# A change to a kernel

A Trainium2 kernel in raw Bass. Each change is traced through the code before it is run; then its result is given, and at the end why.

## The inputs

The reference program's inputs, by name, type and shape:

~~~text
x: float32 [3125, 256]
src: int32 [50000]
dst: int32 [50000]
L0_gnn_W: float32 [256, 256]
L0_gnn_att_src: float32 [4, 64]
L0_gnn_att_dst: float32 [4, 64]
L0_gnn_bias: float32 [256]
L0_mix_Wqkv: float32 [768, 256]
L0_mix_bqkv: float32 [768]
L0_mix_Wproj: float32 [256, 256]
L0_mix_bproj: float32 [256]
L0_mix_temperature: float32 [1, 8, 1, 1]
L0_ffn_Wg: float32 [8, 256]
L0_ffn_bg: float32 [8]
L0_ffn_W1: float32 [8, 1024, 256]
L0_ffn_b1: float32 [8, 1024]
L0_ffn_W2: float32 [8, 256, 1024]
L0_ffn_b2: float32 [8, 256]
~~~

## The kernel

This version passes the check below. Parts that the changes do not touch are left out, as marked.

~~~python
from contextlib import ExitStack, contextmanager
import concourse.bass as bass
from concourse import mybir
F32 = mybir.dt.float32
I32 = mybir.dt.int32
U32 = mybir.dt.uint32
BF16 = mybir.dt.bfloat16
U8 = mybir.dt.uint8
ALU = mybir.AluOpType
ACT = mybir.ActivationFunctionType
X = mybir.AxisListType.X
ds = bass.ds
P = 128
N = 3125
D = 256
# ... lines 16 to 18 left out
NE, HID = 8, 1024
NT = -(-N // P)
TAIL = N - (NT - 1) * P
NP = NT * P
# ... lines 23 to 29 left out
NBK = -(-NP // BW)
# ... lines 31 to 49 left out
TOPK = 2
JB = 4
NJ = (TOPK * N + NE * (P - 1)) // P
NJ += NJ % 2
# ... lines 54 to 64 left out
        if self.i is None:
            self.n += 1
            return self.n
        self.k += 1
        return self.i * self.per + (self.n + self.k)
    @contextmanager
    def loop(self, first, end, per):
        self.n -= first * per
        with self.eng.Fori(first, end) as i:
            self.i, self.per, self.k = i, per, 0
            yield i
            assert self.k == per, (self.k, per)
        self.i = None
        self.n += end * per
def skewed(loop, n, w, parts):
    far = max(lag for _, lag in parts)
    def turn(i, q):
        for part, lag in parts:
            d = (q - lag) // w
            if isinstance(i, int):
                t = i * w + q - lag
                if 0 <= t < n:
                    part(t, t % w, t // w)
            else:
                part(i * w + (q - lag), (q - lag) % w, i + d if d else i)
    first, end = -(-(far + w) // w), n // w
    for i in range(first):
        for q in range(w):
            turn(i, q)
    with loop(first, end) as i:
        for q in range(w):
            turn(i, q)
    for i in range(end, -(-(n + far) // w)):
        for q in range(w):
            turn(i, q)
def gps_layer(nc, x, src, dst, wcat, wgt, att_src, att_dst, gbias, bqkv, wpt, bproj, temp,
              wg, bg, w12, b1, b2, out):
    ctx = ExitStack()
    def sb(name, shape, dt=F32):
        return ctx.enter_context(nc.sbuf_tensor(name, shape, dt))
    def sem(name):
        return ctx.enter_context(nc.semaphore(name))
    def dram(name, shape, dt=F32):
        return nc.dram_tensor(name, shape, dt, kind="Internal").ap()
    def ap(t, off, pairs):
        return bass.AP(t.tensor, t.offset + off, pairs)
    def rows(t, n, w, off=0):
        return ap(t, off, [[0, n], [1, w]])
    with ctx:
        XW = 6
        XC = -(-NT // XW)
        LW = 5
        LC = NT // LW
        assert LC * LW == NT
        h_d = dram("h_d", [NP, D])
        lo_d = dram("lo_d", [EP * P], BF16)
        hi_d = dram("hi_d", [EP * P], U8)
        sc_d = dram("sc_d", [P, GH * EP])
        src_d = dram("src_d", [NG, GE], I32)
        dst_d = dram("dst_d", [NG, GE], I32)
        max_d = dram("max_d", [NG, GE * (GH + 1)])
# ... lines 126 to 132 stand in the diff
        res = sb("res", [P, NT, D])
        acc = sb("acc", [P, NT * ACOL])
        identf = sb("identf", [P, P])
        onesf = sb("onesf", [P, P])
        lower = sb("lower", [P, P])
        blocks = sb("blocks", [P, P])
        iota_f = sb("iota_f", [P, P])
        iota_p = sb("iota_p", [P, 1])
        nas = sb("nas", [P, NT, AH])
        small = sb("small", [P, 612])
        A = arena[:, :]
        G = arena[:, AW:AW + GW]
        C = acc[:, :]
        S = small[:, :]
        def view(base, off, words, pat=None, **kw):
            v = base[:, off:off + words]
            return v.rearrange(pat, **kw) if pat else v
        AP0 = KD * NP
        W0 = AP0 + 11008
        RG0 = W0 + 2304
        OH0 = RG0 + NBUF * SB * TE * ACOL
        WM0 = OH0 + OB * SB * TE * P
        DL0 = WM0 + NS * TE * AH
        G20 = DL0 + 2560
        assert G20 + 388 <= AW + GW, G20
        qT = view(A, 0, KD * NP, "p (g n) -> p g n", g=KD)
        xT = view(A, 0, KD * NP, "p (k n) -> p k n", k=KD)
        XB = 4
        HB = 4
        HX = D + AH
        wh_s = view(C, 0, KD * HX, "p (k n) -> p k n", k=KD)
        wgt_s = view(C, 528, KD * D, "p (k n) -> p k n", k=KD)
        xn = [view(C, 1040 + u * D, D) for u in range(XB)]
        below = view(C, 2064, EP)
        wq_s = view(A, W0, KD * 3 * D, "p (k n) -> p k n", k=KD)
        bqk_s = view(A, W0 + 1536, 2 * D)
        bv_s = view(A, W0 + 2048, D)
        HF = QC * SQ * MD
        EW = 2 * MD + 1 + SQ
        phi = [view(A, AP0 + g * HF, HF, "p (h f) -> p h f", h=QC) for g in range(KD)]
        XE = 3
        ext = [view(A, AP0 + 4096 + u * MH * EW, MH * EW, "p (h c) -> p h c", h=MH) for u in range(XE)]
        o = AP0 + 4096 + XE * MH * EW
        VB = 4
        vb = [view(A, o + u * D, D) for u in range(VB)]
        o += VB * D
        qk = [view(A, o + u * 512, 512, "p (h c) -> p h c", c=MD) for u in range(2)]
        qksq = view(A, o + 1024, 512, "p (h c) -> p h c", c=MD)
        qn = [view(A, o + 1536 + u * D, D, "p (h c) -> p h c", c=MD) for u in range(2)]
        o += 2048
        dv = view(A, o, NS * TE * GH, "p (m h) -> p m h", h=GH)
        assert o + NS * TE * GH <= W0, o
        zsq = [view(A, AP0 + u * QC * BW, QC * BW, "p (h n) -> p h n", h=QC) for u in range(2)]
        o = AP0 + 2 * QC * BW
        ftc = [view(A, AP0 + g * 512, 512) for g in range(KD)]
        lcb = view(A, AP0 + 1024, 4 * P)
        tq, rbc = ([view(A, o + (2 * q + u) * BW, BW) for u in range(2)] for q in range(2))
        o += 4 * BW
        z16 = view(A, o, BW)
        o += BW
        yT = [view(A, o + u * KD * BW, KD * BW, "p (g n) -> p g n", g=KD) for u in range(2)]
        o += 2 * KD * BW
# ... lines 195 to 222 left out
        assert KD * NP % W1P == 0 and (RG0 - KD * NP) % W1P == 0 and (WEND - RG0) % W1P == 0
# ... lines 224 to 265 left out
        zrow = view(A, OH0, D)
# ... lines 267 to 329 left out
        def width(b):
            return min(BW, NP - b * BW)
# ... lines 332 to 431 left out
        s_zero = sem("token_slots_cleared")
# ... lines 433 to 445 left out
        s_fy = sem("expert_results_added")
        s_res = sem("rows_stored")
# ... lines 448 to 513 left out
        zf = view(tables, o2 + 8 * NT, NJ)
        pidx = view(tables, o2 + 8 * NT + NJ, NJ).bitcast(I32)
        pprob = view(tables, o2 + 8 * NT + 2 * NJ, NJ)
        assert o2 + 8 * NT + 3 * NJ <= 2 * NS * TE
# ... lines 518 to 530 left out
        resf = res[:, :, :].rearrange("p t c -> p (t c)")
        slotv = [resf[:, k * NT * 2 * NJ:(k + 1) * NT * 2 * NJ].rearrange("p (t v j) -> p t v j", t=NT, v=2) for k in range(2)]
# ... lines 533 to 535 left out
        EO = 512 + JB * D
        w1c = [view(C, EO + u * KD * HH, KD * HH, "p (k n) -> p k n", k=KD) for u in range(2)]
        hT = [view(C, EO + 2048 + u * HID, HID, "p (c n) -> p c n", c=HC) for u in range(2)]
        ys = [view(C, EO + 4096 + u * D, D) for u in range(2)]
# ... lines 540 to 550 left out
        def own_rows(c, g):
            return hall[:, g, c * LW * P:(c + 1) * LW * P].rearrange("p (t c) -> p t c", t=LW)
# ... lines 553 to 555 left out
        ot = out[0:(NT - 1) * P, :].rearrange("(t p) c -> p t c", p=P)
        block = ctx.enter_context(nc.Block())
        @block.sync
        def _(sp):
            for c in range(XC - 1):
                a, b = c * XW, (c + 1) * XW
                sp.dma_start(res[:, a:b, :], xt[:, a:b, :]).then_inc(s_x[c], 16)
            sp.wait_ge(s_const, 1)
            sp.dma_start(res[0:TAIL, NT - 1, :], x[(NT - 1) * P:N, :]).then_inc(s_x[XC - 1], 16)
            full = E // EP
            def load_edges(t, v, done):
                for a, b in ((0, full - full % 16), (full - full % 16, full)):
                    sp.dma_start(v[a:b, :], t[a * EP:b * EP].rearrange("(p e) -> p e", e=EP)).then_inc(done, 16)
                sp.dma_start(v[full:full + 1, 0:E - full * EP],
                             t[full * EP:E].rearrange("(a e) -> a e", a=1)).then_inc(done, 16)
            sp.wait_ge(s_epad, 1)
            load_edges(src, src_i, s_esrc)
            sp.wait_ge(s_epad, 2)
            load_edges(dst, dsc_i, s_edst_l)
            sp.dma_start(wh_s[:, :, 0:D], wcat[:, :, 0:D]).then_inc(s_wh, 16)
            sp.dma_start(wq_s, wcat[:, :, D:]).then_inc(s_w, 16)
            sp.dma_start(bqk_s, rows(bqkv, P, 2 * D)).then_inc(s_w, 16)
            sp.dma_start(bv_s, rows(bqkv, P, D, 2 * D)).then_inc(s_w, 16)
            sp.dma_start(tempb, rows(temp, P, MH)).then_inc(s_w, 16)
            def store_scores(q):
                sp.wait_ge(s_fe, q + 1)
                for c in range(JB):
                    sp.dma_start(ap(sc_d, (c * NQ + q * FP) * GH * EP, [[EP, NQ], [1, EP]]),
                                 fst[q % 2][c * NQ:(c + 1) * NQ, :]).then_inc(s_scd, 16)
            sp.wait_ge(s_prep, 1)
            for c in range(JB):
                for t, v in ((lo_d, lo_b), (hi_d, hi_b)):
                    sp.dma_start(ap(t, c * EP, [[JB * EP, NQ], [1, EP]]), v[c * NQ:(c + 1) * NQ, :]).then_inc(s_lod, 16)
            sp.wait_ge(s_esrc, 48)
            sp.dma_start(src_d.rearrange("g w -> (g w)").rearrange("(p e) -> p e", e=EP), src_i).then_inc(s_edst, 16)
            sp.wait_ge(s_edst_l, 48)
            sp.dma_start(dst_d.rearrange("g w -> (g w)").rearrange("(p e) -> p e", e=EP), dsc_i).then_inc(s_edst, 16)
            def load_parts(m):
                u = m % LB
                if m >= LB:
                    sp.wait_ge(s_fq, 2 * (m - LB + 1))
                sp.dma_start(lob[u], rows(lo_d, P, NM, m * NM)).then_inc(s_lol[u], 16)
                sp.dma_start(hib[u][0:NHI, :], rows(hi_d, NHI, NM, m * NM)).then_inc(s_lol[u], 16)
            for t in range(NT):
                if t == PART0:
                    sp.wait_ge(s_lod, 16 * 2 * JB)
                if t >= PART0 and (t - PART0) % 2 == 0 and (t - PART0) // 2 < LB:
                    load_parts((t - PART0) // 2)
                sp.wait_ge(s_hrow, t + 1)
                sp.dma_start(h_d[t * P:(t + 1) * P, :], hrow[t % HB][:, 0:D]).then_inc(s_hst[t % HB], 16)
            for m in range(LB, NQ // 2):
                load_parts(m)
                if m == 7:
                    sp.wait_ge(s_slf, 1)
                    for u in range(2):
                        sp.dma_start(dl_d[u * P:(u + 1) * P, :], fdlb[:, u, :]).then_inc(s_dlst, 16)
                if m % 4 == 2 and m > 2:
                    store_scores(m // 4 - 1)
            def load_locals(m):
                if m >= DB:
                    sp.wait_ge(s_dpu, m - DB + 1)
                d = dl_d[m * LS:(m + 1) * LS, :]
                sp.dma_start(dlb[m % DB], bass.AP(d.tensor, d.offset, [[0, P], [1, LS * GE]])).then_inc(s_dl[m % DB], 16)
            sp.wait_ge(s_dlst, 32)
            load_locals(0)
            load_locals(1)
            store_scores(3)
            for u in range(HB):
                sp.wait_ge(s_hst[u], 16 * ((NT + HB - 1 - u) // HB))
            sp.wait_ge(s_sided, 7)
            sp.wait_ge(s_scd, 16 * 4 * JB)
            sp.dma_start(sco.rearrange("p h e -> p (h e)"), sc_d).then_inc(s_scl, 16)
# ... lines 628 to 634 stand in the diff
            sp.dma_start(wg_s, wg).then_inc(s_gw, 16)
            sp.dma_start(b1_s[:, :], b1).then_inc(s_w2, 16)
            for u in range(HB):
                sp.wait_ge(s_hst[u], 16 * ((NT + HB - 1 - u) // HB))
            for b in range(NBK):
                sp.wait_ge(s_tq, KD * (b + 1))
                sp.wait_ge(s_y, KD * (b + 1))
                for g in range(KD):
                    n = width(b) // P
                    sp.dma_start(hall[:, g, b * BW:b * BW + width(b)].rearrange("p (t c) -> p t c", t=n),
                                 ap(h_d, b * BW * D + g * P, [[D, P], [P * D, n], [1, P]])).then_inc(s_hl, 16)
            def load_weights(a, z, parts):
                n = (z - a) // parts
                for i in range(parts):
                    q = slice(a + i * n, a + (i + 1) * n)
                    sp.dma_start(arena[:, q], w12[:, q]).then_inc(s_w1, 16)
            sp.wait_ge(s_mor, NT)
            load_weights(KD * NP, RG0, W1P)
            sp.wait_ge(s_accd, NS)
            load_weights(RG0, WEND, W1P)
            def store_normalized(c):
                sp.wait_ge(s_xn2, (c + 1) * LW)
                sp.dma_start(xn_d[c * LW * P:(c + 1) * LW * P, :].rearrange("(t p) c -> p t c", p=P),
# ... lines 658 to 674 stand in the diff
            st = Steps(pool, g_step)
            pool.memset(res[:, NT - 1, :], 0.0).then_inc(s_const, 1)
            pool.memset(att_s, 0.0).then_inc(s_att, 1)
            pool.memset(identf[:, :], 0.0)
            st(pool.memset(onesf[:, :], 1.0))
            pool.affine_select(out=identf[:, :], in_=identf[:, :], compare_op=ALU.not_equal, fill=1.0,
                               base=0, pattern=[[-1, P]], channel_multiplier=1).then_inc(s_const, 1)
            pool.affine_select(out=lower[:, :], in_=onesf[:, :], compare_op=ALU.is_ge, fill=0.0,
                               base=-1, pattern=[[1, P]], channel_multiplier=-1).then_inc(s_const, 1)
            pool.iota(iota_f[:, :], pattern=[[1, P]], base=0, channel_multiplier=0,
                      allow_small_or_imprecise_dtypes=True).then_inc(s_const, 1)
            pool.iota(iota_p[:, :], pattern=[[0, 1]], base=0, channel_multiplier=1,
                      allow_small_or_imprecise_dtypes=True).then_inc(s_const, 1)
            pool.wait_ge(s_const, 5)
            for s in range(QC):
                q = slice(s * MD, (s + 1) * MD)
                st(pool.iota(pd0[q].rearrange("p (c r i) -> p c r i", c=NQC, r=QC),
                             pattern=[[0, NQC], [0, QC], [1, MD]], base=0, channel_multiplier=-1,
                             allow_small_or_imprecise_dtypes=True))
                st(pool.iota(pd1[q].rearrange("p (c r i) -> p c r i", c=NQC, r=QC),
                             pattern=[[QC, NQC], [1, QC], [1, MD]], base=0, channel_multiplier=-1,
                             allow_small_or_imprecise_dtypes=True))
                pool.iota(pde[q], pattern=[[1, MD]], base=0, channel_multiplier=-1,
                          allow_small_or_imprecise_dtypes=True).then_inc(s_pair, 1)
                pool.wait_ge(s_pair, s + 1)
            pool.wait_ge(s_slot, 1)
            pool.wait_ge(s_edst, 32)
            for u in range(2):
                idx = bass.IndirectOffsetOnAxis(gs_i[:, u:u + 1], 0)
                pool.indirect_dma_start(sl_src[:, u, :], None, src_d, idx).then_inc(s_slg, 16)
                pool.indirect_dma_start(sl_dst[:, u, :], None, dst_d, idx).then_inc(s_slg, 16)
            pool.wait_ge(s_w, 16 * 6)
            pool.wait_ge(s_xn, NT)
            st(pool.tensor_tensor(bres_s, bres_s, bres2, ALU.add))
            for t in range(NT):
                pool.tensor_tensor(res[:, t, :], res[:, t, :], bres_s, ALU.add).then_inc(s_bias, 1)
            for u in range(HB):
                pool.wait_ge(s_hst[u], 16 * ((NT + HB - 1 - u) // HB))
            pool.wait_ge(s_scd, 16 * 4 * JB)
            pool.wait_ge(s_sided, 7)
            def gather(b):
                u = b % NBUF
                if b >= NBUF:
                    pool.wait_ge(s_agg, SB * (b - NBUF + 1))
                for k in range(SB * TE):
                    j = b * SB * TE + k
                    pool.indirect_dma_start(gb[u][:, k, 0:D], None, h_d,
                                            bass.IndirectOffsetOnAxis(tsrc[:, j:j + 1], 0)).then_inc(s_gg[u], 16)
            pool.wait_ge(s_mxd, 32)
            for u in range(2):
                idx = bass.IndirectOffsetOnAxis(gs_i[:, u:u + 1], 0)
                pool.indirect_dma_start(sl_max[:, u].rearrange("p w c -> p (w c)"), None, max_d, idx).then_inc(s_slg, 16)
                pool.indirect_dma_start(sl_sco[:, u].rearrange("p w c -> p (w c)"), None, scr_d, idx).then_inc(s_slg, 16)
            pool.wait_ge(s_dpu, NL)
            for b in range(NBT):
                gather(b)
            pool.wait_ge(s_fin, 2)
            pool.wait_ge(s_hl, 16 * KD * NBK)
            for c in range(1, LC):
                for g in range(KD):
                    v = own_rows(c, g).rearrange("p t (h c) -> p t h c", c=GD)
                    ins = pool.tensor_tensor(v, v, over(f2[:, c * LW:(c + 1) * LW, 2 * g:2 * g + 2], GD), ALU.mult)
                st(ins)
                for g in range(KD):
# ... lines 739 to 745 stand in the diff
                if j >= JB:
                    pool.wait_ge(s_ft, j - JB + 1)
                pool.indirect_dma_start(xf[j % JB], None, xn_d,
                                        bass.IndirectOffsetOnAxis(pidx[:, j:j + 1], 0)).then_inc(s_fx[j % JB], 16)
            def add_results(j):
# ... lines 751 to 761 stand in the diff
                add_results(j)
            pool.wait_ge(s_fy, 16 * NJ)
        @block.scalar
        def _(act):
            A_ = nc.scalar
            def turns(n, w, *parts):
                skewed(act.Fori, n, w, parts)
            act.dma_start(wgt_s, wgt).then_inc(s_attd, 16)
            act.wait_ge(s_att, 1)
            for h in range(GH):
                q = GD * (h % 2)
                for w, a in ((0, att_src), (GH, att_dst)):
                    act.dma_start(att_s[q:q + GD, h // 2, w + h:w + h + 1],
                                  a[h:h + 1, :].rearrange("a c -> c a")).then_inc(s_attd, 16)
            act.dma_start(bres_s, rows(gbias, P, D)).then_inc(s_w, 16)
            act.dma_start(bres2, rows(bproj, P, D)).then_inc(s_w, 16)
            for c in range(XC):
                act.wait_ge(s_var, c + 1)
                A_.activation(rsd[:, XW * c:min(XW * c + XW, NT)], rstd[:, XW * c:min(XW * c + XW, NT)], ACT.Sqrt)\
                  .then_inc(s_sd, 1)
            act.wait_ge(s_wa, 1)
            act.copy(wh_s[:, :, D:HX], ps[:, 7, 0:KD * AH].rearrange("p (k n) -> p k n", k=KD)).then_inc(s_wac, 1)
            def keep_T(t, u):
                act.wait_ge(s_xt, t + 1)
                A_.copy(xT[:, :, t * P:(t + 1) * P], ps[:, u, 0:D].rearrange("p (k n) -> p k n", k=KD)).then_inc(s_xtc, 1)
            def rows_out(t):
                act.wait_ge(s_hp, t + 1)
                if t >= HB:
                    act.wait_ge(s_hst[t % HB], 16 * (t // HB))
                A_.copy(hrow[t % HB], ps[:, 4 + t % 2, 0:HX]).then_inc(s_hrow, 1)
                act.copy(nas[:, t, :], ps[:, 4 + t % 2, D:HX]).then_inc(s_nas, 1)
            for t in range(NT + 1):
                if t < NT:
                    keep_T(t, t % XB)
                if t:
                    rows_out(t - 1)
            for q in range(4):
                act.wait_ge(s_fq, FP * (q + 1))
                if q >= 2:
                    act.wait_ge(s_scd, 16 * JB * (q - 1))
                act.copy(fst[q % 2], ps[:, 6 + q % 2, 0:EP]).then_inc(s_fe, 1)
            def weight_columns(b):
                u = b % NBUF
                if b >= NBUF:
                    act.wait_ge(s_agg, SB * (b - NBUF + 1))
                m = b * SB * TE
                A_.copy(gb[u][:, :, D:ACOL], wm[:, m:m + SB * TE, :])
            def scaled_messages(b):
                u = b % NBUF
                m = b * SB * TE
                act.wait_ge(s_gg[u], 16 * SB * TE * (b // NBUF + 1))
                for k in range(KA, SB * TE):
                    for h in range(GH):
                        v = gb[u][:, k, h * GD:(h + 1) * GD]
                        ins = A_.activation(v, v, ACT.Copy, scale=wm[:, m + k, h:h + 1])
                ins.then_inc(s_wc, 1)
            def edge_columns(step):
                for b in edges(step):
                    weight_columns(b)
                    scaled_messages(b)
            def squares(t):
# ... lines 823 to 859 left out
            for step in range(S_T):
# ... lines 861 to 884 left out
                if step == S_MAX:
# ... lines 886 to 888 left out
                    A_.copy(C[:, 0:4608].rearrange("p (n c) -> p n c", c=D), under(zrow, 4608 // D)).then_inc(s_accz, 1)
                    A_.copy(C[:, 4608 + NS * TE:].rearrange("p (n c) -> p n c", n=8),
                            under(zrow[:, 0:(NT * ACOL - 4608 - NS * TE) // 8], 8)).then_inc(s_accz, 1)
# ... lines 892 to 927 left out
            for c in range(LC):
                act.wait_ge(s_var2, c + 1)
                A_.activation(wait_s[:, c * LW:(c + 1) * LW], wait_w[:, c * LW:(c + 1) * LW], ACT.Sqrt).then_inc(s_sd2, 1)
                act.wait_ge(s_shf, c + 1)
                for t in range(c * LW, (c + 1) * LW + 1):
                    if t < (c + 1) * LW:
                        A_.activation(xn2[:, t, :], res[:, t, :], ACT.Identity, bias=shift2[:, t:t + 1],
                                      scale=wait_w[:, t:t + 1]).then_inc(s_xn2, 1)
                    if t > c * LW:
# ... lines 937 to 956 left out
            turns(NJ, 2, (tokens_T2, 0), (hidden, 1))
        @block.tensor
        def _(pe):
# ... lines 960 to 1081 left out
            def sums(t):
                n = P if t < NT - 1 else TAIL
# ... lines 1084 to 1283 left out
            def gate(t, u, i):
                pe.wait_ge(s_gtc, t + 1)
                for k in range(KD):
                    last = MM(ps[:, t // LW, t % LW * NE:(t % LW + 1) * NE], g2T[u][:, k, :], wg_s[:, k, :], start=(k == 0), stop=(k == KD - 1))
# ... lines 1288 to 1298 left out
            for k in range(TOPK):
                for t in range(NT):
                    if t in SLOT_AT:
                        pe.wait_ge(s_slots, len(SLOT_AT) * k + SLOT_AT.index(t) + 1)
                    n = P if t < NT - 1 else TAIL
                    last = MM(ps[:, 3, 0:2 * NJ], lo1[k][0:n, t, :], slotv[k][0:n, t, :, :].rearrange("p v j -> p (v j)"),
# ... lines 1305 to 1336 left out
            turns(NJ, JB, (tokens_T2, 0), (hidden, 1), (results, 2))
        @block.vector
        def _(dve):
# ... lines 1340 to 1346 left out
            V.memset(zrow, 0.0).then_inc(s_zrow, 1)
# ... lines 1348 to 1377 left out
            for c in range(XC):
                a, b = XW * c, min(XW * c + XW, NT)
                dve.wait_ge(s_x[c], 16)
                for t in range(a, b):
                    ins = V.bn_stats(stats[:, t, :], res[:, t, :])
# ... lines 1383 to 1401 left out
            for t in range(NT):
                if t >= XB:
                    dve.wait_ge(s_xt, t - (XB - 1))
                V.tensor_scalar(xn[t % XB], res[:, t, :], mv[:, t:t + 1, 0], rstd[:, t:t + 1],
# ... lines 1406 to 1594 left out
                    dve.wait_ge(s_b7, 1)
                    V.memset(R3[:, 0:1], -BIG)
                    V.memset(R6[:, 0:1], -BIG)
                    V.memset(R7, 0.0)
                    V.tensor_tensor(R3[:, 1:P], R1[:, 1:P], R1[:, 0:n1], ALU.is_equal)
                    st(V.tensor_tensor(R5[:, 1:P], R2[:, 1:P], R1[:, 0:n1], ALU.is_equal))
                    V.tensor_scalar(R5[:, 1:P], R5[:, 1:P], -1.0, BIG, ALU.add, ALU.mult)
                    st(V.tensor_scalar(R3[:, 1:P], R3[:, 1:P], -1.0, BIG, ALU.add, ALU.mult))
                    st(V.tensor_tensor_scan(R4, R3, R0, -BIG, ALU.add, ALU.max))
                    V.tensor_tensor(R6[:, 1:P], R5[:, 1:P], R4[:, 0:n1], ALU.add).then_inc(s_sh, 1)
                if d == 2:
                    dve.wait_ge(s_tr, 2)
                    V.tensor_copy(cin[:, 0:2, :], ps[:, 6, 3 * P:3 * P + 2 * GH].rearrange("p (q h) -> p q h", q=2))\
                        .then_inc(s_b7, 1)
                    dve.wait_ge(s_b7, 2)
                    for h in range(GH):
                        ins = V.tensor_tensor_scan(fwd[:, :, h], fadd, sco[:, h, :], cin[:, 0, h:h + 1], ALU.add, ALU.max)
                    st(ins)
                    for h in range(GH):
                        ins = V.tensor_tensor_scan(back(mx5[:, :, h]), back(badd), back(fwd[:, :, h]), -BIG, ALU.add, ALU.max)
                    st(ins)
                    V.tensor_copy(chv[:, 0, :], mx5[:, 0, 0:GH]).then_inc(s_sh, 1)
                if d == 3:
                    dve.wait_ge(s_tr, 3)
                    V.tensor_copy(R0, ps[0:GH, 6, 0:P]).then_inc(s_b7, 1)
                    dve.wait_ge(s_b7, 3)
                    V.memset(R3[:, n1:P], -BIG)
                    V.memset(R6[:, n1:P], -BIG)
                    V.tensor_tensor(R3[:, 0:n1], R2[:, 0:n1], R2[:, 1:P], ALU.is_equal)
                    st(V.tensor_tensor(R7[:, 0:n1], R1[:, 0:n1], R2[:, 1:P], ALU.is_equal))
                    V.tensor_scalar(R5[:, 0:n1], R7[:, 0:n1], -1.0, BIG, ALU.add, ALU.mult)
                    st(V.tensor_scalar(R3[:, 0:n1], R3[:, 0:n1], -1.0, BIG, ALU.add, ALU.mult))
                    st(V.tensor_tensor_scan(back(R4), back(R3), back(R0), -BIG, ALU.add, ALU.max))
                    V.tensor_tensor(R6[:, 0:n1], R5[:, 0:n1], R4[:, 1:P], ALU.add).then_inc(s_sh, 1)
                if d == 4:
                    dve.wait_ge(s_tr, 4)
                    V.tensor_copy(cin[:, 0:2, :], ps[:, 6, 3 * P:3 * P + 2 * GH].rearrange("p (q h) -> p q h", q=2))\
                        .then_inc(s_b7, 1)
                    dve.wait_ge(s_b7, 4)
                    for h in range(GH):
                        V.tensor_tensor_scan(back(mx5[:, :, h]), back(badd), back(fwd[:, :, h]), cin[:, 0, h:h + 1],
                                             ALU.add, ALU.max)
                    V.tensor_scalar(mx5[:, 0:EP - 1, GH], badd[:, 0:EP - 1], -1.0, None, ALU.is_lt)
                    V.tensor_scalar(mx5[:, EP - 1, GH:GH + 1], cin[:, 1, 0:1], -1.0, 1.0, ALU.mult, ALU.add).then_inc(s_shr, 1)
            def local_onehots(m):
                dve.wait_ge(s_dl[m % DB], DL_BASE[m % DB] + 16 * (m // DB) + 16)
                V.tensor_scalar(dlb[m % DB], dlb[m % DB], iota_p[:, 0:1], None, ALU.is_equal).then_inc(s_oht, 1)
            def local_values(i):
                n = 2 * LS * TE
                dve.wait_ge(s_dpu, 2 * i + 2)
                V.tensor_reduce(dv[:, i * n:(i + 1) * n, :].rearrange("p m h -> p (m h)"),
                                ps[:, 5 + i % 2 * 2, 0:n * 12].rearrange("p (k q) -> p k q", q=3), X, ALU.add).then_inc(s_dv, 1)
            def bulk_weights():
                w0, w1 = wm[:, :, 0:GH], wm[:, :, GH:AH]
                dve.wait_ge(s_slw, 10)
                dve.wait_ge(s_dv, NL // 2)
                st(V.tensor_tensor(w0, w0, dv, ALU.add))
                st(V.tensor_tensor(dv, dv, w1, ALU.add))
                V.scalar_tensor_tensor(w0, w0, 0.2, w0, ALU.mult, ALU.max)
                st(V.scalar_tensor_tensor(dv, dv, 0.2, dv, ALU.mult, ALU.max))
                st(V.tensor_tensor(w1, w1, over(flag, GH), ALU.mult))
                V.tensor_tensor(w0, w0, dv, ALU.subtract).then_inc(s_wl, 1)
# ... lines 1657 to 1663 stand in the diff
                    local_values(i)
                for i in local_pairs(step):
                    local_onehots(2 * i)
                    local_onehots(2 * i + 1)
            for step in range(S_T):
                t = step
                if step:
                    locals_of(step)
                if 0 <= t - 2 < NT:
                    done = norms_a(t - 2)
                    done = norms_b(t - 2, done)
                    unit(t - 2, done)
                if 0 <= t - 3 < NT:
                    pairs(t - 3, 0)
                if 0 <= t - 1 < NT:
                    summed = squares_a(t - 1)
                    squares_b(t - 1, summed)
                if 0 <= t - 3 < NT:
                    pairs(t - 3, 1)
                if t < NT:
                    heads(t)
                if step == 0:
                    locals_of(0)
                if 0 <= step - S_SCAN < 5:
                    scan(step - S_SCAN)
                if step == S_BULK:
                    bulk_weights()
                edge_batches(step)
            dve.wait_ge(s_kv, KD * NT)
            bl = blocks[:, :].rearrange("p (h c) -> p h c", c=MD)
            for g in range(KD):
                V.tensor_scalar(ftc[g], ps[:, g, :], 0.5, None, ALU.mult)
                b = ps[:, 2, g * P:(g + 1) * P]
                V.tensor_tensor(lcb[:, g * P:(g + 1) * P].rearrange("p (h c) -> p h c", c=MD),
                                under(b[:, MD + 1:2 * MD + 1], QC), bl, ALU.mult)
                V.scalar_tensor_tensor(lcb[:, (KD + g) * P:(KD + g + 1) * P].rearrange("p (h c) -> p h c", c=MD),
                                       under(b[:, 0:MD], QC), 0.25, bl, ALU.mult, ALU.mult)
                V.scalar_tensor_tensor(gram[g].rearrange("p (h c) -> p h c", c=MD), under(b[:, 2 * MD + 2:3 * MD + 2], QC), 0.5, bl,
                                       ALU.mult, ALU.mult)
                V.tensor_copy(sk[g][:, :], b[:, 2 * MD + 1:2 * MD + 2])
                ins = V.tensor_copy(sv[g][:, :], b[:, MD:MD + 1])
            ins.then_inc(s_kvc, 1)
            edge_batches(S_T)
            dve.wait_ge(s_cft, 1)
            for g in range(KD):
                V.tensor_copy(coef[g], ps[:, 3 + g, :])
            V.tensor_copy(lc, ps[:, 5, :]).then_inc(s_kvc, 1)
            edge_batches(S_T + 1)
            dve.wait_ge(s_cft, 2)
            dve.wait_ge(s_kvc, 2)
            for g in range(KD):
                ins = V.tensor_copy(coef[g][0:MD, 0:P], ps[0:MD, 0, g * P:(g + 1) * P])
            ins.then_inc(s_kvc, 1)
            edge_batches(S_T + 2)
            edge_batches(S_T + 3)
            def gram_terms(r):
                b, g = r // KD, r % KD
                w = width(b)
                dve.wait_ge(s_t, r + 1)
                if r >= 2:
                    dve.wait_ge(s_rb, r - 1)
# ... lines 1725 to 1733 left out
            def inverses(r):
                n = width(r // KD) // P * QC
                dve.wait_ge(s_dn, r + 1)
                st(V.tensor_scalar(rt[:, 0:n], ps[:, 5, 0:n], float(N), None, ALU.add))
                st(V.reciprocal(rt[:, 0:n], rt[:, 0:n]))
                V.tensor_copy(tq[r % 2][:, 0:n * MD].rearrange("p (n c) -> p n c", c=MD), over(rt[:, 0:n], MD)).then_inc(s_den, 1)
            def add_mixed(m):
                dve.wait_ge(s_mo, m + 1)
                V.tensor_tensor(res[:, m, :], res[:, m, :], ps[:, 5, 0:D], ALU.add).then_inc(s_mor, 1)
# ... lines 1743 to 1783 left out
            V.tensor_scalar(rowval, iota_p[:, :], float(TAIL), None, ALU.is_lt)
            dve.wait_ge(s_gw, 32)
            def best(c):
                q = slice(c * LW, (c + 1) * LW)
                dve.wait_ge(s_gs, (c + 1) * LW)
                st(V.tensor_tensor(gsc[:, q, :], ps[:, c, 0:LW * NE].rearrange("p (t e) -> p t e", e=NE),
                                   under(bgb, LW), ALU.add))
                for t in range(c * LW, (c + 1) * LW):
                    ins = V.max(top[:, t, :], gsc[:, t, :])
                st(ins)
                for t in range(c * LW, (c + 1) * LW):
                    ins = V.max_index(topi[:, t, :], top[:, t, :], gsc[:, t, :])
                st(ins)
            def scales(c):
                q = slice(c * LW, (c + 1) * LW)
# ... lines 1799 to 1802 left out
            for c in range(LC + 1):
                if c < LC:
                    q = slice(c * LW, (c + 1) * LW)
# ... lines 1806 to 1811 left out
                    if c == 0:
                        st(V.tensor_tensor(accv[:, q, 0:D], accv[:, q, 0:D], res[:, q, :], ALU.add))
                    else:
                        scales(c - 1)
                        dve.wait_ge(s_own, c)
                    for g in range(KD):
                        ins = V.tensor_tensor(res[:, q, g * P:(g + 1) * P], accv[:, q, g * P:(g + 1) * P], own_rows(c, g), ALU.add)
                    ins.then_inc(s_att2, 1)
                    dve.wait_ge(s_att2, c + 1)
                    for t in range(c * LW, (c + 1) * LW):
                        ins = V.bn_stats(stats2[:, t, :], res[:, t, :])
                    st(ins)
                    for t in range(c * LW, (c + 1) * LW):
                        ins = V.bn_aggr(mv2[:, t, :], stats2[:, t, :])
                    st(ins)
                    V.tensor_scalar(wait_w[:, q], mv2[:, q, 1], EPS_LN, None, ALU.add).then_inc(s_var2, 1)
                else:
                    scales(c - 1)
                if c >= 2:
                    best(c - 2)
            best(LC - 1)
            V.tensor_tensor(egap[:, :], top[:, :, 1], top[:, :, 0], ALU.subtract).then_inc(s_sel, 1)
            st(V.tensor_copy(ti, topi[:, :, 0:2]))
            for k in range(TOPK):
                ins = V.tensor_tensor(msk[k], under(iota_e, NT), over(ti[:, :, k], NE), ALU.is_equal)
            st(ins)
            for k in range(TOPK):
                ins = V.tensor_scalar(msk[k][:, NT - 1, :], msk[k][:, NT - 1, :], rowval[:, 0:1], None, ALU.mult)
            st(ins)
            V.tensor_tensor(msum, msk[0], msk[1], ALU.add).then_inc(s_sel, 1)
            dve.wait_ge(s_fine, 2)
            st(V.tensor_scalar(pr[0][:, :], eexp[:, :], 1.0, None, ALU.add))
            st(V.reciprocal(pr[0][:, :], pr[0][:, :]))
            st(V.tensor_tensor(pr[1][:, :], eexp[:, :], pr[0][:, :], ALU.mult))
            st(V.tensor_scalar(idv, tile0[:, 0:NT], iota_p[:, 0:1], None, ALU.add))
            st(V.tensor_scalar(idv, idv, float(-NP), None, ALU.add))
            dve.wait_ge(s_pre, 1)
            tot = ps[:, 1, 0:NX].rearrange("p (t e) -> p t e", e=NE)
            for e in range(NE):
                ins = V.tensor_tensor_scan(cum[:, :, e], tot[:, :, e], zeros_e[:, 0:NT], 0.0, ALU.add, ALU.add)
            st(ins)
            st(V.tensor_tensor(pos, cum, tot, ALU.subtract))
            st(V.tensor_tensor(pos, pos, ps[:, 0, 0:NX].rearrange("p (t e) -> p t e", e=NE), ALU.add))
            st(V.tensor_scalar(nti, cum[:, NT - 1, :], float(P - 1), None, ALU.add))
            st(V.tensor_scalar(nti, nti, P.bit_length() - 1, None, ALU.logical_shift_right))
            st(V.tensor_copy(ntl, nti))
            st(V.tensor_tensor_scan(endj, ntl, zeros_e[:, 0:NE], 0.0, ALU.add, ALU.add))
            st(V.tensor_tensor(basej, endj, ntl, ALU.subtract))
            st(V.tensor_scalar(basej, basej, float(P), None, ALU.mult))
            st(V.tensor_tensor(pos, pos, under(basej, NT), ALU.add))
            st(V.tensor_scalar(cnt_e, endj, iota_p[:, 0:1], None, ALU.is_le, ALU.add, accum_out=ej))
            V.tensor_scalar(ejc, ej, float(NE - 1), None, ALU.min).then_inc(s_sel, 1)
            for k in range(TOPK):
                st(V.tensor_tensor(mp, msk[k], pos, ALU.mult))
                st(V.tensor_reduce(posf[k][:, :], mp, X, ALU.add))
                ins = V.tensor_copy(posi[k][:, :], posf[k][:, :])
            ins.then_inc(s_pos, 1)
            dve.wait_ge(s_pos, 1)
            for k in range(TOPK):
                V.tensor_scalar(hl_i[:, k, 0, :], posi[k][:, :], P.bit_length() - 1, None, ALU.logical_shift_right)
                ins = V.tensor_scalar(hl_i[:, k, 1, :], posi[k][:, :], P - 1, None, ALU.bitwise_and)
# ... lines 1873 to 1879 stand in the diff
                    V.tensor_tensor(lo1[k][:, q, :], under(iota_f[:, :], n), over(hl_f[:, k, 1, q], P), ALU.is_equal)
                    ids, prob = slotv[k][:, q, 0, :], slotv[k][:, q, 1, :]
                    st(V.tensor_tensor(prob, under(iota_f[:, 0:NJ], n), over(hl_f[:, k, 0, q], NJ), ALU.is_equal))
                    st(V.tensor_tensor(ids, prob, over(idv[:, q], NJ), ALU.mult))
                    V.tensor_tensor(prob, prob, over(pr[k][:, q], NJ), ALU.mult).then_inc(s_slots, 1)
            dve.wait_ge(s_pre, 2)
            V.tensor_copy(ej_row[:, :], ps[0:1, 2, 0:P]).then_inc(s_ej, 1)
            dve.wait_ge(s_perm, 1)
            st(V.tensor_scalar(zf, ps[:, 3, 0:NJ], 0.0, iota_p[:, 0:1], ALU.is_equal, ALU.mult))
            st(V.scalar_tensor_tensor(zf, ps[:, 3, 0:NJ], float(NP), zf, ALU.add, ALU.add))
            V.tensor_copy(pprob, ps[:, 3, NJ:2 * NJ])
            V.tensor_copy(pidx, zf).then_inc(s_tok, 1)
            dve.wait_ge(s_w2, 32)
            def first_weights(j, u, i):
                e = dve.value_load(ej_row[0:1, ds(j, 1)], min_val=0, max_val=NE - 1)
                for n_ in range(2):
                    if late(j, 1):
                        dve.wait_ge(s_f1, 2 * j - (1 - n_))
                    V.tensor_copy(w1c[n_], w1_s[:, ds(e, 1), :, n_ * HH:(n_ + 1) * HH].rearrange("p o k n -> p (o k) n"))\
                        .then_inc(s_w1c, 1)
            def results(j, u, i):
                v = u % 2
                e = dve.value_load(ej_row[0:1, ds(j, 1)], min_val=0, max_val=NE - 1)
                dve.wait_ge(s_f2, j + 1)
                if late(j, 2):
                    dve.wait_ge(s_fy, 16 * (j - 1))
                V.tensor_tensor(ys[v], ps[:, 5 + v, 0:D], b2_s[:, ds(e, 1), :].rearrange("p o c -> p (o c)"), ALU.add)\
                    .then_inc(s_f2c, 1)
                dve.wait_ge(s_f2c, j + 1)
                V.tensor_scalar(ys[v], ys[v], pprob[:, ds(j, 1)], None, ALU.mult).then_inc(s_fw, 1)
            dve.wait_ge(s_ej, 1)
            dve.wait_ge(s_w1, 16 * 3 * W1P)
            turns(NJ, JB, 0, (first_weights, 0), (results, 2))
def kernel(**inputs):
    import numpy as np
    import concourse.bacc as bacc
    from concourse.bass_utils import run_bass_kernel_spmd
    get = {k: np.asarray(v) for k, v in inputs.items()}
    def chunks(w):
        return w.reshape(-1, 128, w.shape[-1]).transpose(1, 0, 2)
    w1 = get["L0_ffn_W1"].transpose(0, 2, 1).reshape(NE, KD, P, HID).transpose(2, 0, 1, 3)
    w2 = get["L0_ffn_W2"].transpose(0, 2, 1).reshape(NE, HC, P, D).transpose(2, 0, 1, 3)
    arrays = {
        "x": get["x"], "src": get["src"], "dst": get["dst"],
        "wcat": chunks(np.concatenate([get["L0_gnn_W"], get["L0_mix_Wqkv"].T], axis=1)),
        "wgt": chunks(get["L0_gnn_W"].T),
        "att_src": get["L0_gnn_att_src"], "att_dst": get["L0_gnn_att_dst"], "gbias": get["L0_gnn_bias"],
        "bqkv": get["L0_mix_bqkv"], "wpt": chunks(get["L0_mix_Wproj"].T), "bproj": get["L0_mix_bproj"],
        "temp": get["L0_mix_temperature"].reshape(MH),
        "wg": chunks(get["L0_ffn_Wg"].T), "bg": get["L0_ffn_bg"],
        "w12": np.concatenate([w1.reshape(P, -1), w2.reshape(P, -1)], axis=1), "b1": get["L0_ffn_b1"].reshape(NE, HC, P).transpose(2, 0, 1).reshape(P, NE * HC),
        "b2": get["L0_ffn_b2"],
    }
    nc = bacc.Bacc("TRN2", target_bir_lowering=False, num_devices=1)
    args, feed = [], {}
    for name, a in arrays.items():
        a = np.ascontiguousarray(a)
        feed[f"in_{name}"] = a
        args.append(nc.dram_tensor(f"in_{name}", a.shape, mybir.dt.from_np(a.dtype), kind="ExternalInput").ap())
    out = nc.dram_tensor("out", (N, D), F32, kind="ExternalOutput").ap()
    gps_layer(nc, *args, out)
    r = run_bass_kernel_spmd(nc, [feed], core_ids=[0])
    return r.results[0]["out"]
~~~

## The check

Each version is built for the chip and then run in the instruction-level simulator with its race detector on. The run must end, and the outputs must be finite and agree with the reference within bounds. A version can fail by a data race, a semaphore race, a deadlock, NaN or inf, wrong values, a read of memory that it has not written, or a refusal by the build. The simulator fills memory that was never written with NaN and refuses most reads of bytes that still belong to an earlier tile.

## Change 1, to the kernel above

~~~diff
--- before.py
+++ after.py
@@ -126,7 +126,6 @@
         scr_d = dram("scr_d", [NG, GE * GH])
         dl_d = dram("dl_d", [NSP, GE], BF16)
         xn_d = dram("xn_d", [NP + P, D])
-        sum_d = dram("sum_d", [NP + P, D])
         AW = 32000
         GW = 4164
         arena = sb("arena", [P, AW + GW])
@@ -628,7 +627,6 @@
             for m in range(2, NL):
                 load_locals(m)
             sp.dma_start(xn_d[NP:NP + P, :], zrow).then_inc(s_zero, 16)
-            sp.dma_start(sum_d[NP:NP + P, :], zrow).then_inc(s_zero, 16)
             sp.wait_ge(s_wl, 1)
             sp.dma_start(wpt_s, wpt).then_inc(s_wpt, 16)
             sp.dma_start(bgb, rows(bg, P, NE)).then_inc(s_gw, 16)
@@ -658,17 +656,16 @@
                              xn2[:, c * LW:(c + 1) * LW, :]).then_inc(s_xst, 16)
             for c in range(LC):
                 sp.wait_ge(s_att2, c + 1)
-                sp.dma_start(sum_d[c * LW * P:(c + 1) * LW * P, :].rearrange("(t p) c -> p t c", p=P),
-                             res[:, c * LW:(c + 1) * LW, :]).then_inc(s_res, 16)
+                a, b = c * LW, min((c + 1) * LW, NT - 1)
+                sp.dma_start(ot[:, a:b, :], res[:, a:b, :]).then_inc(s_res, 16)
+                if c == LC - 1:
+                    sp.dma_start(out[(NT - 1) * P:N, :], res[0:TAIL, NT - 1, :]).then_inc(s_res, 16)
                 if c:
                     store_normalized(c - 1)
             store_normalized(LC - 1)
             load_weights(0, KD * NP, W1P)
             sp.wait_ge(s_pos, 1)
             sp.dma_start(b2_s, ap(b2, 0, [[0, P], [D, NE], [1, D]])).then_inc(s_w2, 16)
-            sp.wait_ge(s_fy, 16 * NJ)
-            sp.dma_start(out.rearrange("n c -> (n c)").rearrange("(p w) -> p w", p=P),
-                         sum_d[0:N, :].rearrange("n c -> (n c)").rearrange("(p w) -> p w", p=P)).then_inc(s_res, 16)
             sp.wait_ge(s_res, 16 * (LC + 1))
         @block.gpsimd
         def _(pool):
@@ -739,7 +736,7 @@
                     v = own_rows(c, g)
                     ins = pool.tensor_tensor(v, v, res[:, c * LW:(c + 1) * LW, g * P:(g + 1) * P], ALU.add)
                 ins.then_inc(s_own, 1)
-            pool.wait_ge(s_zero, 32)
+            pool.wait_ge(s_zero, 16)
             pool.wait_ge(s_xst, 16 * LC)
             pool.wait_ge(s_tok, 1)
             def load_tokens(j):
@@ -751,11 +748,12 @@
                 if j:
                     pool.wait_ge(s_fy, 16 * j)
                 pool.wait_ge(s_fw, j + 1)
-                pool.indirect_dma_start(sum_d, bass.IndirectOffsetOnAxis(pidx[:, j:j + 1], 0),
-                                        ys[j % 2], None, compute_op=ALU.add).then_inc(s_fy, 16)
+                pool.indirect_dma_start(out, bass.IndirectOffsetOnAxis(pidx[:, j:j + 1], 0),
+                                        ys[j % 2], None, bounds_check=N - 1, oob_is_err=False,
+                                        compute_op=ALU.add).then_inc(s_fy, 16)
             for j in range(JB - 1):
                 load_tokens(j)
-            pool.wait_ge(s_res, 16 * LC)
+            pool.wait_ge(s_res, 16 * (LC + 1))
             for j in range(NJ):
                 if j + JB - 1 < NJ:
                     load_tokens(j + JB - 1)
@@ -1657,7 +1655,7 @@
                 V.memset(flag, 0.0).then_inc(s_accz, 1)
                 dve.wait_ge(s_accz, 3)
                 dve.wait_ge(s_we, 1)
-                dve.wait_ge(s_zero, 32)
+                dve.wait_ge(s_zero, 16)
                 dve.wait_ge(s_bias, NT)
             def locals_of(step):
                 for i in local_pairs(step - 1):
@@ -1873,7 +1871,7 @@
             st(ins)
             st(V.tensor_copy(hl_f, hl_i))
             dve.wait_ge(s_xst, 16 * LC)
-            dve.wait_ge(s_res, 16 * LC)
+            dve.wait_ge(s_res, 16 * (LC + 1))
             for k in range(TOPK):
                 for a, z in zip(SLOT_AT, SLOT_AT[1:] + (NT,)):
                     q, n = slice(a, z), z - a
~~~

### Trace

1. The hunks in order.
   - Declarations: DRAM `sum_d` goes.
   - SP: the `sum_d` pad-row store on `s_zero` goes, leaving the `xn_d` one.
   - SP: the chunk stores of `res` now go to `ot` (a view of `out`) plus a tail store to `out[(NT - 1) * P:N, :]`, all on `s_res`. The final `s_fy` wait and the `sum_d` to `out` copy go.
   - Pool: the `s_zero` wait drops from 32 to 16.
   - Pool: the scatter-add targets `out` with `bounds_check=N - 1, oob_is_err=False`, and the `s_res` wait becomes `16 * (LC + 1)`.
   - Vector: the `s_zero` wait drops to 16.
   - Vector: the `s_res` wait becomes `16 * (LC + 1)`.

2. Constants. N = 3125, NT = 25, TAIL = 3125 - 3072 = 53, NP = 3200. LW = 5 and LC = 5. NJ = (6250 + 8*127)//128 = 56, which is already even.

3. Does any printed use of `sum_d` survive? Its uses were the pad store, the chunk stores, the final copy and the scatter-add. Each is removed or redirected, so no dangling name remains in the printed lines. `ot` is defined before the block as `out[0:(NT - 1) * P, :].rearrange("(t p) c -> p t c", p=P)`, of shape [128, 24, 256], so the new name is bound.

4. `s_zero`. Increments now: one DMA, `sp.dma_start(xn_d[NP:NP + P, :], zrow).then_inc(s_zero, 16)`, so the total is 16. The Vector wait in `bulk_weights` at 16 needs that one DMA to have read `zrow` before the region at OH0 is reused. The Trainium skill says the full 16 of a DMA means all its data has landed, so 16 is exact. The Pool wait at 16 orders the pad rows of `xn_d` before the token gathers. Could a wait at 32 remain and hang? Both printed ones are changed; no other prints.

5. Chunk stores on SP, by trip.
   - c = 0: waits for `s_att2` ≥ 1, a = 0, b = min(5, 24) = 5; `ot[:, 0:5, :]` from `res[:, 0:5, :]`, shapes [128, 5, 256] on both sides.
   - c = 2: a = 10, b = 15.
   - c = 4: waits for `s_att2` ≥ 5, a = 20, b = min(25, 24) = 24, four tiles; then `out[3072:3125, :]` from `res[0:53, 24, :]`, 53 rows of 256 on both sides.

   Rows written: 24*128 + 53 = 3125, each once. Every row of `out` thus has an initial value before any add, and the regions are disjoint.

6. The source of these stores. `res[:, q, ...]` is written by the Vector adds whose last instruction increments `s_att2`; SP waits for c + 1 before the chunk, as it did for the old destination. The tail store sits under the wait for 5, after tile 24's write. No new unordered read of `res` appears.

7. `s_res` count. Five chunk stores and one tail store give 6*16 = 96 = `16 * (LC + 1)`. The closing SP wait is 96, the Pool wait 96 and the Vector wait 96. Can a wait pass early because different DMAs fill the count? All three printed waits ask for the whole total, so every increment is necessary and no partial sum satisfies one. In the old code the waits at 80 were reached before a sixth increment could exist; now six increments exist and the waits match.

8. Reuse of `res` by the Vector engine. `slotv` lies in `resf`, words 0 to 2*25*112 = 5600 of 6400 per partition, which overlaps tiles 0 to 21. The wait for 96 covers all chunks and the tail store, so the slot writes come after every store's read.

9. A cycle through the new waits? The sixth store needs only `s_att2` ≥ 5. Before it SP runs `store_normalized(0)` to `store_normalized(2)`, which need `s_xn2` up to 15, made by the Scalar engine from `s_var2` and `s_shf`. The Vector engine signals `s_att2`, `s_var2` and the rest inside its c loop, long before its wait on `s_res`. The Pool wait for 96 follows `load_tokens(0..2)`, gated by `s_tok`, which the Vector engine signals after its own `s_res` wait. SP's later `s_pos` wait precedes only `b2_s`, and `s_pos` is signalled before the Vector wait on `s_res`. No loop forms.

10. Index values of the scatter. `idv` is token id minus 3200; `V.scalar_tensor_tensor(zf, ps[:, 3, 0:NJ], float(NP), zf, ALU.add, ALU.add)` gives the id for a filled slot. For an empty slot the sum is zero, so the index is 3200 + p, from 3200 to 3327. Token 0 appears as -3200, so it is not mistaken for empty. The PE reads only `0:n` rows with n = 53 on the last tile, so ids stop at 3124. Do empty slots write past `out`? Every one exceeds `N - 1` = 3124, and the access is told that out-of-bounds is no error, so those rows are dropped. Real ids are at most 3124 and are kept. The old pad rows took additions nobody read, so dropping them changes no value.

11. Is the add legal and free of lost updates? It is issued from GpSimd, and the Trainium skill ties accumulation in a DMA to that software path. The skill warns that repeated destination indices in one DMA lose addends. A block of 128 slots belongs to one expert (`basej` is a multiple of 128), and a token's two experts differ, so the valid indices are unique; empty ones are distinct and dropped. Between blocks, `pool.wait_ge(s_fy, 16 * j)` precedes add j: j = 0 has none, j = 28 waits 448, j = 55 waits 880. The initial stores precede add 0 by the wait for 96. Hence each read-modify-write is ordered.

12. Does a block with dropped rows still give 16 on `s_fy`? The skill says all 16 engines post +1 on the software path whatever the transfer shape; it does not discuss dropped rows. `oob_is_err=False` is the form meant for this, so nothing printed points to a missing increment.

13. End of run. The removed SP wait on `s_fy` guarded only the removed copy. Pool closes with `pool.wait_ge(s_fy, 16 * NJ)` = 896, so the last add lands before the kernel ends. `ys[v]` reuse by the Vector engine still waits `16 * (j - 1)`, unchanged.

14. Weighing: no fault follows from the printed lines. The riskiest new access is the scatter-add straight into `out` with indices above 3124; `bounds_check=N - 1, oob_is_err=False` closes the range, and the Pool wait for 96 closes the order against the initial stores. The remaining doubt lies in unprinted waits and the treatment of dropped rows. The forecast is a pass.

Verdict before the run: it passes the check (chance of passing: 88 in 100).

### Result

The version passed the check. It also gave the right result on a Trainium2 chip.

## Why change 1 passed

A near version deadlocked:

~~~text
DeadlockException: Deadlock detected!
simulate(): machine quiescent with 8 timeline(s) still parked — deadlock:
  The program has branches, so an instruction said to be still to come may never run.
  Core 0: DVE is stuck at I-11835 (EventSemaphore, just before kernel.py:1526): token_slots_cleared (Sem220) is 16 and must be >= 32. Everything found on this core that adds to it has run; SP I-248 (DMACopy, kernel.py:629) is the last in program order.
[cut]
~~~

From that version to this one:

~~~diff
--- before.py
+++ after.py
@@ -1656,5 +1656,5 @@
                 dve.wait_ge(s_accz, 3)
                 dve.wait_ge(s_we, 1)
-                dve.wait_ge(s_zero, 32)
+                dve.wait_ge(s_zero, 16)
                 dve.wait_ge(s_bias, NT)
             def locals_of(step):
@@ -1872,5 +1872,5 @@
             st(V.tensor_copy(hl_f, hl_i))
             dve.wait_ge(s_xst, 16 * LC)
-            dve.wait_ge(s_res, 16 * LC)
+            dve.wait_ge(s_res, 16 * (LC + 1))
             for k in range(TOPK):
                 for a, z in zip(SLOT_AT, SLOT_AT[1:] + (NT,)):
~~~

The deciding rule is plain counting in the code: no wait may ask for more than the remaining increments supply. Removing `sum_d` also removes one of the two DMAs on `s_zero`. Only the `xn_d[NP:NP + P, :]` store is left, so the semaphore ends at 16. This version lowers both printed waits, in Pool and in `bulk_weights`, to `wait_ge(s_zero, 16)`.

The near version kept `dve.wait_ge(s_zero, 32)`. Its message names that wait: `token_slots_cleared` "is 16 and must be >= 32", with SP I-248 the last instruction found that adds to it. Vector parks there for ever. The message itself gives the semaphore and both values.

The other risk is adding straight into `out`. Rows 0 to 3124 are first written by five chunk stores and one tail store, 6 × 16 = 96 on `s_res`. Pool's `wait_ge(s_res, 16 * (LC + 1))` holds the first add until all have landed. Successive adds are ordered by `s_fy`. Empty slots index 3200 to 3327, above `N - 1` = 3124, and fall under `bounds_check=N - 1, oob_is_err=False`. The version also gave the right result on a chip.

The trace in hindsight. The forecast was right. Step 4 decided it: it counted one DMA, 16, and checked both waits, the very fault of the near version. Steps 7 and 11 closed the store-before-add order with 96, and step 11 the order of successive adds with 448, 880. Step 10 leaned on the left-out line that sets `tile0`; step 11 took it that a token's two experts differ, which rests on how `V.max_index` picks. Step 12 took the effect of dropped rows on `s_fy` partly on the meaning of `oob_is_err=False`. The simulator pass and, separately, the right result on the chip bear out that 896 is reached with rows dropped.

To carry over. When a change removes a DMA that increments a shared semaphore, recount the total and check every wait on that semaphore, on every engine, against the new sum.
